# A change to a kernel

A Trainium2 kernel in raw Bass. Each change is traced through the code before it is run; then its result is given, and at the end why.

## The inputs

From the reference program:

~~~python
kernel_name = 'mk_xattn_ffn_d1_seqx_r8_694b48'
~~~

The reference program's inputs, by name, type and shape:

~~~text
x: float32 [8, 256, 128]
ctx_2048: float32 [8, 512, 256]
L0_xattn_w_qkv: float32 [384, 128]
L0_xattn_w_proj: float32 [128, 128]
L0_xattn_b_proj: float32 [128]
L0_ffn_conf_w: float32 [8, 128]
L0_ffn_conf_b: float32 [8]
L0_ffn_gate_w: float32 [8, 512, 128]
L0_ffn_up_w: float32 [8, 512, 128]
L0_ffn_down_w: float32 [8, 128, 512]
L0_ffn_wealth: float32 [8]
~~~

## The kernel

This version passes the check below.

~~~python
from contextlib import ExitStack
import numpy as np
import concourse.bass as bass
from concourse import mybir
F32 = mybir.dt.float32
F32R = mybir.dt.float32r
I32 = mybir.dt.int32
ALU = mybir.AluOpType
ACT = mybir.ActivationFunctionType
AX = mybir.AxisListType
P = 128
B, N, C = 8, 256, 128
NC_ = 512
HEADS, D = 16, 8
QT = N // P
CT = NC_ // P
KT = CT + QT
KEYS = KT * P
TILES = B * QT
G = 4
T = HEADS // G
QUADS = B * T
ROWS = 32
SPLIT = 3 * D
SCALE = float(D) ** -0.5
EPS = 1e-5
E, I = 8, 512
IC = I // P
BANK = 512
def layernorm(vec, act, src, dst, stats, aggr, rstd, done):
    stats_in, aggr_in, std_in, rstd_in, norm_out = done
    def vector_stats():
        for i in range(TILES):
            vec.bn_stats(stats[:, i, :], src[:, i, :])\
               .then_inc(stats_in, 1)
        for i in range(TILES):
            vec.wait_ge(stats_in, i + 1)
            vec.bn_aggr(aggr[:, i, :], stats[:, i, :]).then_inc(aggr_in, 1)
    def scalar_std(eps):
        act.wait_ge(aggr_in, TILES)
        act.activation(rstd[:, 0, :], aggr[:, :, 1], ACT.Sqrt, bias=eps, scale=1.0).then_inc(std_in, 1)
    def vector_norm(i, first=False):
        if first:
            vec.wait_ge(std_in, 1)
            vec.reciprocal(rstd[:, 1, :], rstd[:, 0, :]).then_inc(rstd_in, 1)
            vec.wait_ge(rstd_in, 1)
        vec.tensor_scalar(dst[:, i, :], src[:, i, :], aggr[:, i, 0:1], rstd[:, 1, i:i + 1],
                          ALU.subtract, ALU.mult).then_inc(norm_out, 1)
    return vector_stats, scalar_std, vector_norm
def project(nc, m, d):
    with ExitStack() as ctx:
        sem = lambda name: ctx.enter_context(nc.semaphore(name))
        x_in, w_in = sem("x_in"), sem("w_in")
        ident_zero, ident_done, const_done = sem("ident_zero"), sem("ident_done"), sem("const_done")
        ln = [sem(n) for n in ("ln1_stats", "ln1_aggr", "ln1_std", "ln1_rstd", "ln1_norm")]
        xt_filled, xt_copied = sem("xt_filled"), sem("xt_copied")
        qkv_filled, qkv_copied = sem("qkv_filled"), sem("qkv_copied")
        bias_filled, bias_copied = sem("bias_filled"), sem("bias_copied")
        stats = ctx.enter_context(nc.sbuf_tensor("ln1_stats_sb", [P, TILES, 6], F32))
        aggr = ctx.enter_context(nc.sbuf_tensor("ln1_aggr_sb", [P, TILES, 2], F32))
        rstd = ctx.enter_context(nc.sbuf_tensor("ln1_rstd_sb", [P, 2, TILES], F32))
        xn = ctx.enter_context(nc.sbuf_tensor("xn", [P, TILES, C], F32))
        xnT = ctx.enter_context(nc.sbuf_tensor("xnT", [P, 2, P], F32))
        wqkv = ctx.enter_context(nc.sbuf_tensor("wqkv", [P, 3 * C], F32))
        xt_ps = [ctx.enter_context(nc.psum_tensor(f"xt_ps{i}", [P, BANK], F32)) for i in range(2)]
        qkv_ps = [ctx.enter_context(nc.psum_tensor(f"qkv_ps{i}", [P, BANK], F32)) for i in range(2)]
        block = ctx.enter_context(nc.Block())
        @block.sync
        def _(sp):
            sp.dma_start(m.x[:], d["x"].rearrange("b (t p) c -> p (b t) c", p=P)).then_inc(x_in, 16)
            sp.dma_start(wqkv[:], d["w_qkvT"]).then_inc(w_in, 16)
            sp.dma_start(m.wproj[:], d["w_projT"]).then_inc(w_in, 16)
            sp.dma_start(m.bproj[:], d["b_proj"].rearrange("(a c) -> a c", a=1)).then_inc(w_in, 16)
            for b in range(B):
                sp.dma_start(m.context[:, b * CT:(b + 1) * CT, :],
                             d["ctx"][b].rearrange("(t p) f -> p t f", p=P)).then_inc(m.context_in[b], 16)
            for w, src in ((m.gate, "gateT"), (m.up, "upT")):
                sp.dma_start(w[:], d[src].rearrange("e p i -> p e i")).then_inc(m.gate_up_in, 16)
        @block.gpsimd
        def _(pool):
            pool.memset(m.ident[:], 0.0).then_inc(ident_zero, 1)
            pool.memset(m.ones[:], 1.0).then_inc(const_done, 1)
            pool.memset(m.eps[:], EPS).then_inc(const_done, 1)
            pool.wait_ge(ident_zero, 1)
            pool.affine_select(out=m.ident[:], in_=m.ident[:], compare_op=ALU.not_equal, fill=1.0, base=0,
                               pattern=[[-1, P]], channel_multiplier=1).then_inc(ident_done, 1)
            pool.wait_ge(ident_done, 1)
            pool.tensor_copy(m.ident_r[:], m.ident[:]).then_inc(ident_done, 1)
            pool.memset(m.key_rows[:, :, :, :, SPLIT:SPLIT + 2].bitcast(F32), 1.0).then_inc(const_done, 1)
            pool.memset(m.key_rows[:, :, :, :, SPLIT + 2:ROWS].bitcast(F32), 0.0).then_inc(const_done, 1)
            pool.memset(m.query_rows[:, :, :, :, SPLIT:ROWS].bitcast(F32), 0.0).then_inc(const_done, 1)
            pool.memset(m.value_cols[:, :, :, :, D:D + 1], 1.0).then_inc(const_done, 1)
            pool.memset(m.value_cols[:, :, :, :, D + 1:ROWS], 0.0).then_inc(const_done, 1)
        @block.vector
        def _(vec):
            vector_stats, _, vector_norm = layernorm(vec, None, m.x, xn, stats, aggr, rstd, ln)
            vec.wait_ge(x_in, 16)
            vector_stats()
            vector_norm(0, first=True)
            vector_norm(1)
            vec.wait_ge(bias_filled, 1)
            vec.tensor_copy(m.bias[:], xt_ps[0][:, 0:C]).then_inc(bias_copied, 1)
            for i in range(TILES):
                if i + 2 < TILES:
                    vector_norm(i + 2)
                vec.wait_ge(xt_filled, i + 1)
                if i >= 2:
                    vec.wait_ge(qkv_filled, i - 1)
                vec.tensor_copy(xnT[:, i % 2, :], xt_ps[i % 2][:, 0:P]).then_inc(xt_copied, 1)
            vec.wait_ge(bias_copied, 1)
            vec.tensor_tensor(m.x[:], m.x[:], m.bias[:].unsqueeze(1).to_broadcast([P, TILES, C]), ALU.add)
        @block.scalar
        def _(act):
            _, scalar_std, _ = layernorm(None, act, m.x, xn, stats, aggr, rstd, ln)
            act.wait_ge(const_done, 2)
            scalar_std(m.eps[:])
            for i in range(TILES):
                act.wait_ge(qkv_filled, i + 1)
                act.activation(m.qkv[:, i, 0:C], qkv_ps[i % 2][:, 0:C], ACT.Copy, scale=SCALE)
                act.activation(m.qkv[:, i, C:3 * C], qkv_ps[i % 2][:, C:3 * C], ACT.Copy).then_inc(qkv_copied, 1)
        @block.tensor
        def _(pe):
            pe.wait_ge(w_in, 48)
            pe.wait_ge(const_done, 1)
            pe.matmul(xt_ps[0][:, 0:C], m.ones[0:1, :], m.bproj[0:1, :], start=True, stop=True).then_inc(bias_filled, 1)
            pe.wait_ge(ident_done, 1)
            for i in range(TILES + 1):
                if i < TILES:
                    pe.wait_ge(ln[4], i + 1)
                    if i == 0:
                        pe.wait_ge(bias_copied, 1)
                    if i >= 2:
                        pe.wait_ge(xt_copied, i - 1)
                    pe.transpose(xt_ps[i % 2][:, 0:P], xn[:, i, :], m.ident[:]).then_inc(xt_filled, 1)
                if i >= 1:
                    j = i - 1
                    pe.wait_ge(xt_copied, j + 1)
                    if j >= 2:
                        pe.wait_ge(qkv_copied, j - 1)
                    pe.matmul(qkv_ps[j % 2][:, 0:3 * C], xnT[:, j % 2, :], wqkv[:], start=True, stop=True)\
                      .then_inc(qkv_filled, 1)
UNIT_BANKS = 2
UNITS = KT
MAXES = 3 * G
EARLY = 3 * MAXES // 4
SHIFT_SLOT, OUT_SLOT, ATTN_SLOT, KEYS_SLOT, QUERIES_SLOT = 2, 3, 4, 4, 5
PV_SLOTS = [(), (0,), (1,), (2,), (3, 4), (5,)]
def attend(nc, m, d):
    with ExitStack() as ctx:
        sem = lambda name: ctx.enter_context(nc.semaphore(name))
        high_ready = sem("high_ready")
        rows_ready = sem("rows_ready")
        values_ready = sem("values_ready")
        keys_filled, keys_copied = sem("keys_filled"), sem("keys_copied")
        plain_copied = sem("plain_copied")
        max_filled, max_done = sem("max_filled"), sem("max_done")
        negmax_ready = sem("negmax_ready")
        shifted_filled, shifted_copied = sem("shifted_filled"), sem("shifted_copied")
        exp_filled, exp_done = sem("exp_filled"), sem("exp_done")
        pv_filled, pv_copied = sem("pv_filled"), sem("pv_copied")
        out_filled, out_done = sem("out_filled"), sem("out_done")
        attnT_filled, attnT_copied = sem("attnT_filled"), sem("attnT_copied")
        proj_filled, proj_done = sem("proj_filled"), sem("proj_done")
        blocks_zero = sem("blocks_zero")
        chain = sem("chain")
        rsum_ready = sem("rsum_ready")
        max_part = ctx.enter_context(nc.sbuf_tensor("max_part", [P, 2, G, 2, QT], F32))
        rowmax = ctx.enter_context(nc.sbuf_tensor("rowmax", [P, 2, G, QT], F32))
        plain = [ctx.enter_context(nc.sbuf_tensor(f"plain{i}", [P, G, N], F32R)) for i in range(2)]
        shifted = [ctx.enter_context(nc.sbuf_tensor(f"shifted{i}", [P, G, N], F32R)) for i in range(2)]
        probs = [ctx.enter_context(nc.sbuf_tensor(f"probs{i}", [P, KT, G, N], F32)) for i in range(2)]
        pv_sb = ctx.enter_context(nc.sbuf_tensor("pv_sb", [P, N], F32))
        rsum = ctx.enter_context(nc.sbuf_tensor("rsum", [P, 2, QT, G, 1], F32))
        attn = ctx.enter_context(nc.sbuf_tensor("attn", [P, QT, C], F32))
        attnT = ctx.enter_context(nc.sbuf_tensor("attnT", [P, QT, P], F32))
        exp_ps = [ctx.enter_context(nc.psum_tensor(f"exp_ps{i}", [P, UNIT_BANKS * BANK], F32)) for i in range(2)]
        max_ps = [ctx.enter_context(nc.psum_tensor(f"max_ps{i}", [P, BANK], F32)) for i in range(2)]
        pv_ps = ctx.enter_context(nc.psum_tensor("pv_ps", [P, BANK], F32))
        shared_ps = ctx.enter_context(nc.psum_tensor("shared_ps", [P, BANK], F32))
        shared_r = shared_ps[:].bitcast(F32R)
        block = ctx.enter_context(nc.Block())
        def steps(engine, step):
            for s in range(3):
                step(Step(0, s))
            with engine.Fori(0, B - 2) as b:
                for r in range(3, T + 3):
                    step(Step(b, r))
            for b in range(B - 2, B):
                for r in range(3, T + 3):
                    step(Step(b, r))
        class Step:
            def __init__(self, b, r):
                self.b, self.r, self.s = b, r, b * T + r
                inner = not isinstance(b, int)
                self.transposes = inner or self.s + 3 < QUADS
                self.early_maxes = inner or self.s + 2 < QUADS
                self.maxes = inner or self.s + 1 < QUADS
                self.scores = inner or self.s < QUADS
                self.product = inner or 1 <= self.s <= QUADS
                self.output = inner or 2 <= self.s < QUADS + 2
                self.transpose_out = r == T + 1
                self.project = r == T + 2
        @block.gpsimd
        def _(pool):
            heads = lambda ap: ap.rearrange("p k (g d) -> p k g d", d=D)
            def fill_rows(b, t, values):
                cols = lambda first: slice(first + G * D * t, first + G * D * (t + 1))
                ctx_k = heads(m.context[:, bass.ts(b, CT), cols(0)])
                own_k = heads(m.qkv[:, bass.ts(b, QT), cols(C)])
                own_q = heads(m.qkv[:, bass.ts(b, QT), cols(0)])
                kr, qr = m.key_rows[:, t], m.query_rows[:, t]
                for src, dst in ((ctx_k, kr[:, 0:CT]), (own_k, kr[:, CT:KT])):
                    pool.tensor_copy(dst[:, :, :, 0:D], src).then_inc(high_ready, 1)
                    pool.tensor_copy(dst[:, :, :, 2 * D:3 * D], src).then_inc(high_ready, 1)
                pool.tensor_copy(qr[:, :, :, 0:D], own_q).then_inc(high_ready, 1)
                pool.tensor_copy(qr[:, :, :, D:2 * D], own_q).then_inc(high_ready, 1)
                values()
                pool.tensor_tensor(kr[:, 0:CT, :, D:2 * D], ctx_k, kr[:, 0:CT, :, 0:D], ALU.subtract)\
                    .then_inc(rows_ready, 1)
                pool.tensor_tensor(kr[:, CT:KT, :, D:2 * D], own_k, kr[:, CT:KT, :, 0:D], ALU.subtract)\
                    .then_inc(rows_ready, 1)
                pool.tensor_tensor(qr[:, :, :, 2 * D:3 * D], own_q, qr[:, :, :, 0:D], ALU.subtract)\
                    .then_inc(rows_ready, 1)
            def fill_values(b, t):
                cols = lambda first: slice(first + G * D * t, first + G * D * (t + 1))
                pool.tensor_copy(m.value_cols[:, t, 0:CT, :, 0:D], heads(m.context[:, bass.ts(b, CT), cols(C)]))\
                    .then_inc(values_ready, 1)
                pool.tensor_copy(m.value_cols[:, t, CT:KT, :, 0:D], heads(m.qkv[:, bass.ts(b, QT), cols(2 * C)]))\
                    .then_inc(values_ready, 1)
            for half in plain + shifted:
                pool.memset(half[:].bitcast(F32), 0.0).then_inc(blocks_zero, 1)
            for b in range(B):
                pool.wait_ge(m.context_in[b], 16)
            def fill_quad(b, t):
                s = b * T + t
                def values():
                    if not (isinstance(b, int) and t == 0):
                        if not isinstance(b, int):
                            pool.wait_ge(pv_filled, s - T)
                        pool.wait_ge(high_ready, s * 6 + 6)
                        fill_values(b if t else b - 1, (t - 1) % T)
                    else:
                        pool.wait_ge(high_ready, 6)
                fill_rows(b, t, values)
            for t in range(T):
                fill_quad(0, t)
            with pool.Fori(1, B) as b:
                for t in range(T):
                    pool.wait_ge(shifted_filled, b * T + (t - T + 1))
                    fill_quad(b, t)
            pool.wait_ge(pv_filled, QUADS - T)
            fill_values(B - 1, T - 1)
        @block.scalar
        def _(act):
            def copy_keys(s, t, half):
                act.wait_ge(keys_filled, s * 2 + (half + 1))
                cols = slice(half * BANK, min((half + 1) * BANK, KEYS))
                act.activation(m.keys[:, t, cols], shared_r[:, 0:cols.stop - cols.start], ACT.Copy)\
                   .then_inc(keys_copied, 1)
                for g in range(G if half else 0):
                    rows = slice(ROWS * g, ROWS * g + SPLIT)
                    act.activation(plain[t % 2][rows, g, :], shared_r[rows, N:2 * N], ACT.Copy)\
                       .then_inc(plain_copied, 1)
            def copy_shifted(s, parity):
                act.wait_ge(shifted_filled, s + 1)
                for g in range(G):
                    rows = slice(ROWS * g, ROWS * (g + 1))
                    act.activation(shifted[parity][rows, g, :], shared_r[rows, 0:N], ACT.Copy)\
                       .then_inc(shifted_copied, 1)
            def step(g):
                b, r, s = g.b, g.r, g.s
                for u in range(UNITS):
                    if u == SHIFT_SLOT and g.maxes:
                        copy_shifted(s + 1, (r + 1) % 2)
                    if u == ATTN_SLOT and g.transpose_out:
                        act.wait_ge(attnT_filled, b + 1)
                        act.activation(attnT[:], shared_ps[:, 0:QT * P].rearrange("p (q n) -> p q n", n=P), ACT.Copy)\
                           .then_inc(attnT_copied, 1)
                    if u == KEYS_SLOT and g.transposes:
                        copy_keys(s + 3, (r + 3) % T, 0)
                    if u == QUERIES_SLOT and g.transposes:
                        copy_keys(s + 3, (r + 3) % T, 1)
                    if g.scores:
                        if u == 0 and (g.output or r >= 2):
                            act.wait_ge(pv_filled, s - 1)
                        act.wait_ge(exp_filled, s * UNITS + (u + 1))
                        act.activation(probs[r % 2][:, u], exp_ps[u % 2][:].rearrange("p (g n) -> p g n", n=N),
                                       ACT.Exp).then_inc(exp_done, 1)
                    if u == 0 and g.output:
                        act.wait_ge(pv_filled, s - 1)
                        if r > 2:
                            act.wait_ge(out_filled, s - 2)
                        act.activation(pv_sb[:], pv_ps[:, 0:N], ACT.Copy).then_inc(pv_copied, 1)
            act.wait_ge(blocks_zero, 4)
            for q in range(2):
                copy_keys(q, q, 0)
                copy_keys(q, q, 1)
            copy_shifted(0, 0)
            copy_keys(2, 2, 0)
            copy_keys(2, 2, 1)
            steps(act, step)
        @block.vector
        def _(vec):
            def reduce_unit(s, w, par):
                g, part = divmod(w, 3)
                vec.wait_ge(max_filled, s * MAXES + (w + 1))
                if part < 2:
                    out, bank = max_part[:, par, g, 0, part:part + 1], max_ps[w % 2][:]
                else:
                    out, bank = max_part[:, par, g, 1, :], max_ps[w % 2][:].rearrange("p (q n) -> p q n", n=N)
                vec.reduce_max(out, bank, axis=AX.X).then_inc(max_done, 1)
            def negate_max(s, t, par):
                slot = lambda n: m.query_rows[:, t, :, :, n].rearrange("p q g -> p g q")
                vec.wait_ge(max_done, s * MAXES + MAXES)
                vec.tensor_tensor(rowmax[:, par], max_part[:, par, :, 0], max_part[:, par, :, 1], ALU.max)\
                   .then_inc(chain, 1)
                vec.wait_ge(chain, s * 2 + 1)
                vec.tensor_scalar(slot(SPLIT), rowmax[:, par], -1.0, None, ALU.mult).then_inc(chain, 1)
                vec.wait_ge(chain, s * 2 + 2)
                vec.scalar_tensor_tensor(slot(SPLIT + 1), rowmax[:, par], -1.0, slot(SPLIT), ALU.mult, ALU.subtract)\
                   .then_inc(negmax_ready, 1)
            def normalize(g):
                t, par = (g.r - 2) % T, g.r % 2
                quad_out = shared_ps[:, 0:QT * P].rearrange("p (q g k) -> p q g k", q=QT, g=G)
                vec.wait_ge(out_filled, g.s - 1)
                vec.reciprocal(rsum[:, par], quad_out[:, :, :, D:D + 1]).then_inc(rsum_ready, 1)
                vec.wait_ge(rsum_ready, g.s - 1)
                if g.project:
                    vec.wait_ge(attnT_filled, g.b + 1)
                vec.tensor_tensor(attn[:, :, G * D * t:G * D * (t + 1)].rearrange("p q (g k) -> p q g k", g=G),
                                  quad_out[:, :, :, 0:D], rsum[:, par].to_broadcast([P, QT, G, D]), ALU.mult)\
                   .then_inc(out_done, 1)
            def step(g):
                b, r, s = g.b, g.r, g.s
                if g.maxes:
                    reduce_unit(s + 1, EARLY, (r + 1) % 2)
                if g.project:
                    vec.wait_ge(proj_filled, b + 1)
                    vec.tensor_tensor(m.x[:, bass.ts(b, QT), :],
                                      shared_ps[:, 0:QT * C].rearrange("p (q c) -> p q c", c=C),
                                      m.x[:, bass.ts(b, QT), :], ALU.add).then_inc(proj_done, 1)
                if g.maxes:
                    for w in range(EARLY + 1, MAXES):
                        reduce_unit(s + 1, w, (r + 1) % 2)
                    negate_max(s + 1, (r + 1) % T, (r + 1) % 2)
                for w in range(EARLY):
                    if g.early_maxes:
                        reduce_unit(s + 2, w, r % 2)
                    if w == EARLY // 3 and g.output:
                        normalize(g)
            for w in range(MAXES):
                reduce_unit(0, w, 0)
            negate_max(0, 0, 0)
            for w in range(EARLY):
                reduce_unit(1, w, 1)
            steps(vec, step)
        @block.tensor
        def _(pe):
            def transpose_rows(s, t, half):
                if half == 0:
                    pe.wait_ge(rows_ready, s * 3 + 3)
                else:
                    pe.wait_ge(keys_copied, s * 2 + 1)
                for k in range(4 * half, 4 * half + 4):
                    tile = m.key_rows[:, t, k] if k < KT else m.query_rows[:, t, k - KT]
                    mm = pe.transpose(shared_r[:, (k % 4) * P:(k % 4 + 1) * P],
                                      tile.rearrange("p g k -> p (g k)"), m.ident_r[:])
                mm.then_inc(keys_filled, 1)
            def max_unit(s, w, t, wait=True):
                g, part = divmod(w, 3)
                if w == 0:
                    pe.wait_ge(keys_copied, s * 2 + 2)
                    pe.wait_ge(plain_copied, s * G + G)
                if wait:
                    pe.wait_ge(max_done, s * MAXES + (w - 1))
                if part < 2:
                    mm = pe.matmul(max_ps[w % 2][:], plain[t % 2][:, g, part * P:(part + 1) * P],
                                   m.keys[:, t, 0:NC_], start=True, stop=True)
                else:
                    for q in range(QT):
                        mm = pe.matmul(max_ps[w % 2][:, q * N:(q + 1) * N],
                                       plain[t % 2][:, g, q * P:(q + 1) * P], m.keys[:, t, NC_:KEYS],
                                       start=True, stop=True)
                mm.then_inc(max_filled, 1)
            def shift_rows(s, t):
                pe.wait_ge(negmax_ready, s + 1)
                for q in range(QT):
                    mm = pe.transpose(shared_r[:, q * P:(q + 1) * P],
                                      m.query_rows[:, t, q].rearrange("p g k -> p (g k)"), m.ident_r[:])
                mm.then_inc(shifted_filled, 1)
            def exp_unit(s, u, t, par, wait=True):
                if u == 0:
                    pe.wait_ge(shifted_copied, s * G + G)
                if wait:
                    pe.wait_ge(exp_done, s * UNITS + (u - 1))
                for half in range(UNIT_BANKS):
                    mm = pe.matmul(exp_ps[u % 2][:, half * BANK:(half + 1) * BANK], m.keys[:, t, u * P:(u + 1) * P],
                                   shifted[par][:, 2 * half:2 * half + 2, :], start=True, stop=True)
                mm.then_inc(exp_filled, 1)
            def pv_tile(s, k, t, par):
                if k == 0:
                    pe.wait_ge(exp_done, s * UNITS + UNITS)
                    pe.wait_ge(values_ready, s * 2 + 2)
                    pe.wait_ge(pv_copied, s)
                for g in range(G):
                    mm = pe.matmul(pv_ps[ROWS * g:ROWS * (g + 1), 0:N], m.value_cols[:, t, k, g, :],
                                   probs[par][:, k, g, :], start=(k == 0), stop=(k == KT - 1))
                if k == KT - 1:
                    mm.then_inc(pv_filled, 1)
            def step(g):
                b, r, s = g.b, g.r, g.s
                t, par = r % T, r % 2
                t1, t2 = (r + 1) % T, (r + 2) % T
                units = [(s + 1, w, t1) for w in range(EARLY, MAXES)] if g.maxes else []
                units += [(s + 2, w, t2) for w in range(EARLY)] if g.early_maxes else []
                def next_max():
                    if units:
                        max_unit(*units.pop(0))
                for u in range(UNITS):
                    next_max()
                    if u == 0 and g.project:
                        pe.wait_ge(attnT_copied, b + 1)
                        if g.early_maxes:
                            pe.wait_ge(plain_copied, s * G + 3 * G)
                        for q in range(QT):
                            mm = pe.matmul(shared_ps[:, q * C:(q + 1) * C], attnT[:, q, :], m.wproj[:],
                                           start=True, stop=True)
                        mm.then_inc(proj_filled, 1)
                    if u == SHIFT_SLOT and g.maxes:
                        if g.early_maxes:
                            pe.wait_ge(keys_copied, s * 2 + 6)
                            pe.wait_ge(plain_copied, s * G + 3 * G)
                        else:
                            pe.wait_ge(out_done, s - 2)
                        if g.project:
                            pe.wait_ge(proj_done, b + 1)
                        shift_rows(s + 1, t1)
                    if u == OUT_SLOT and g.output:
                        if g.maxes:
                            pe.wait_ge(shifted_copied, s * G + 2 * G)
                        else:
                            pe.wait_ge(out_done, s - 2)
                        pe.wait_ge(pv_copied, s - 1)
                        for q in range(QT):
                            mm = pe.transpose(shared_ps[:, q * P:(q + 1) * P], pv_sb[:, q * P:(q + 1) * P], m.ident[:])
                        mm.then_inc(out_filled, 1)
                    if u == ATTN_SLOT and g.transpose_out:
                        pe.wait_ge(out_done, s - 1)
                        for q in range(QT):
                            mm = pe.transpose(shared_ps[:, q * P:(q + 1) * P], attn[:, q, :], m.ident[:])
                        mm.then_inc(attnT_filled, 1)
                    if g.scores:
                        exp_unit(s, u, t, par, wait=r > 0 or u >= 2)
                    if u == KEYS_SLOT and g.transposes:
                        if g.output:
                            pe.wait_ge(out_done, s - 1)
                        else:
                            pe.wait_ge(shifted_copied, s * G + 2 * G)
                        if g.transpose_out:
                            pe.wait_ge(attnT_copied, b + 1)
                        transpose_rows(s + 3, (r + 3) % T, 0)
                    if u == QUERIES_SLOT and g.transposes:
                        transpose_rows(s + 3, (r + 3) % T, 1)
                    next_max()
                    if g.product:
                        for k in PV_SLOTS[u]:
                            pv_tile(s - 1, k, (r - 1) % T, 1 - par)
            transpose_rows(0, 0, 0)
            transpose_rows(0, 0, 1)
            for q in range(1, 2):
                pe.wait_ge(keys_copied, 2)
                pe.wait_ge(plain_copied, G)
                transpose_rows(q, q, 0)
                transpose_rows(q, q, 1)
            for w in range(MAXES):
                max_unit(0, w, 0, wait=w >= 2)
            pe.wait_ge(keys_copied, 4)
            pe.wait_ge(plain_copied, 2 * G)
            shift_rows(0, 0)
            pe.wait_ge(shifted_copied, G)
            transpose_rows(2, 2, 0)
            transpose_rows(2, 2, 1)
            for w in range(EARLY):
                max_unit(1, w, 1)
            steps(pe, step)
class Memory:
    def __init__(self, nc, ctx):
        sb = lambda name, shape, dt=F32: ctx.enter_context(nc.sbuf_tensor(name, shape, dt))
        self.x = sb("x", [P, TILES, C])
        self.context = sb("context", [P, B * CT, 2 * C])
        self.qkv = sb("qkv", [P, TILES, 3 * C])
        self.key_rows = sb("key_rows", [P, T, KT, G, ROWS], F32R)
        self.query_rows = sb("query_rows", [P, T, QT, G, ROWS], F32R)
        self.value_cols = sb("value_cols", [P, T, KT, G, ROWS])
        self.keys = sb("keys", [P, T, KEYS], F32R)
        self.wproj = sb("wproj", [P, C])
        self.bproj = sb("bproj", [1, C])
        self.bias = sb("bias", [P, C])
        self.ones = sb("ones", [P, P])
        self.eps = sb("eps_sb", [P, 1])
        self.ident = sb("ident", [P, P])
        self.ident_r = sb("ident_r", [P, P], F32R)
        self.gate, self.up = sb("gate", [P, E, I]), sb("up", [P, E, I])
        self.gate_up_in = ctx.enter_context(nc.semaphore("gate_up_in"))
        self.context_in = [ctx.enter_context(nc.semaphore(f"context_in{b}")) for b in range(B)]
def build(nc, d, out):
    with ExitStack() as ctx:
        m = Memory(nc, ctx)
        project(nc, m, d)
        attend(nc, m, d)
        experts(nc, m, d, out)
CHUNK = 4
CHUNKS = TILES // CHUNK
def experts(nc, m, d, out):
    with ExitStack() as ctx:
        sem = lambda name: ctx.enter_context(nc.semaphore(name))
        sb = lambda name, shape, dt=F32: ctx.enter_context(nc.sbuf_tensor(name, shape, dt))
        psum = lambda name: ctx.enter_context(nc.psum_tensor(name, [P, BANK], F32))
        ln = [sem(n) for n in ("ln2_stats", "ln2_aggr", "ln2_std", "ln2_rstd", "ln2_norm")]
        router_in, down_in, mask_zero, mask_ready = sem("router_in"), sem("down_in"), sem("mask_zero"), sem("mask_ready")
        ht_filled, ht_copied = sem("ht_filled"), sem("ht_copied")
        const_filled, const_copied = sem("const_filled"), sem("const_copied")
        logits_filled, logits_done, conf_done = sem("logits_filled"), sem("logits_done"), sem("conf_done")
        gap_ready, weights_done = sem("gap_ready"), sem("weights_done")
        route = sem("route")
        gate_filled, up_filled = sem("gate_filled"), sem("up_filled")
        silu_done, act_done = sem("silu_done"), sem("act_done")
        y_filled, y_done = sem("y_filled"), sem("y_done")
        stored = sem("stored")
        stats, aggr, rstd = sb("ln2_stats_sb", [P, TILES, 6]), sb("ln2_aggr_sb", [P, TILES, 2]), sb("ln2_rstd_sb", [P, 2, TILES])
        h = sb("h", [P, TILES, C])
        hT = sb("hT", [P, TILES * P])
        down = sb("down", [P, E, IC, C])
        conf_w = sb("conf_w", [P, E])
        conf_rows = sb("conf_rows", [1, 2 * E])
        conf_all = sb("conf_all", [P, 2, E])
        earlier = sb("earlier", [P, E, E])
        z, bids = sb("z", [P, TILES, E]), sb("bids", [P, TILES, E])
        pair, pair2 = sb("pair", [P, TILES, E, E]), sb("pair2", [P, TILES, E, E])
        rank = sb("rank", [P, TILES, E])
        top = sb("top", [P, 2, TILES, E])
        picked = sb("picked", [P, 2, TILES, E])
        best = sb("best", [P, 2, TILES, 1])
        gap, weight = sb("gap", [P, 2, TILES, 1]), sb("weight", [P, 2, TILES, 1])
        combine = sb("combine", [P, TILES, E])
        silu = sb("silu", [P, 2, BANK])
        act_T = sb("act_T", [P, 2, IC, BANK])
        t_ps = [psum(f"t_ps{i}") for i in range(2)]
        gate_ps, up_ps = [psum(f"gate_ps{i}") for i in range(2)], [psum(f"up_ps{i}") for i in range(2)]
        y_ps = [psum(f"y_ps{i}") for i in range(2)]
        block = ctx.enter_context(nc.Block())
        @block.sync
        def _(sp):
            sp.dma_start(conf_w[:], d["conf_wT"]).then_inc(router_in, 16)
            sp.dma_start(conf_rows[:, 0:E], d["conf_b"].rearrange("(a e) -> a e", a=1)).then_inc(router_in, 16)
            sp.dma_start(conf_rows[:, E:2 * E], d["wealth"].rearrange("(a e) -> a e", a=1)).then_inc(router_in, 16)
            sp.dma_start(down[:], d["downT"].rearrange("e (c p) h -> p e c h", p=P)).then_inc(down_in, 16)
            sp.wait_ge(y_done, CHUNKS * E * CHUNK)
            sp.dma_start(out.rearrange("b (t p) c -> p (b t) c", p=P), m.x[:]).then_inc(stored, 16)
            sp.wait_ge(stored, 16)
        @block.gpsimd
        def _(pool):
            pool.memset(earlier[:], 1.0).then_inc(mask_zero, 1)
            pool.wait_ge(mask_zero, 1)
            pool.affine_select(out=earlier[:], in_=earlier[:], compare_op=ALU.is_gt, fill=0.0, base=0,
                               pattern=[[1, E], [-1, E]], channel_multiplier=0).then_inc(mask_ready, 1)
        @block.scalar
        def _(act):
            _, scalar_std, _ = layernorm(None, act, m.x, h, stats, aggr, rstd, ln)
            scalar_std(m.eps[:])
            for k in range(CHUNKS):
                act.wait_ge(ht_filled, k + 1)
                act.activation(hT[:, k * BANK:(k + 1) * BANK], t_ps[k % 2][:], ACT.Copy).then_inc(ht_copied, 1)
            act.wait_ge(logits_done, 1)
            act.activation(bids[:], z[:], ACT.Sigmoid).then_inc(conf_done, 1)
            act.wait_ge(gap_ready, 2)
            act.activation(weight[:], gap[:], ACT.Sigmoid).then_inc(weights_done, 1)
            with act.Fori(0, CHUNKS) as c:
                for e in range(E):
                    for i in range(IC):
                        n = (c * E + e) * IC + i
                        act.wait_ge(gate_filled, n + 1)
                        if e * IC + i >= 2:
                            act.wait_ge(act_done, n - 1)
                        else:
                            act.wait_ge(act_done, c * (E * IC))
                        act.activation(silu[:, i % 2, :], gate_ps[i % 2][:], ACT.Silu).then_inc(silu_done, 1)
        @block.vector
        def _(vec):
            vector_stats, _, vector_norm = layernorm(vec, None, m.x, h, stats, aggr, rstd, ln)
            vector_stats()
            for i in range(TILES):
                vector_norm(i, first=i == 0)
            vec.wait_ge(const_filled, 1)
            vec.tensor_copy(conf_all[:], t_ps[0][:, 0:2 * E].rearrange("p (k e) -> p k e", e=E)).then_inc(const_copied, 1)
            vec.wait_ge(const_copied, 1)
            vec.wait_ge(logits_filled, 1)
            over_tiles = lambda ap: ap.unsqueeze(1).to_broadcast([P, TILES, E])
            vec.tensor_tensor(z[:], t_ps[1][:, 0:TILES * E].rearrange("p (t e) -> p t e", e=E),
                              over_tiles(conf_all[:, 0, :]), ALU.add).then_inc(logits_done, 1)
            steps = [0]
            def then(op):
                steps[0] += 1
                op.then_inc(route, 1)
                vec.wait_ge(route, steps[0])
            vec.wait_ge(conf_done, 1)
            then(vec.tensor_tensor(bids[:], bids[:], over_tiles(conf_all[:, 1, :]), ALU.mult))
            pairs = [P, TILES, E, E]
            this, other = bids[:].unsqueeze(3).to_broadcast(pairs), bids[:].unsqueeze(2).to_broadcast(pairs)
            vec.wait_ge(mask_ready, 1)
            then(vec.tensor_tensor(pair[:], other, this, ALU.is_equal))
            then(vec.tensor_tensor(pair[:], pair[:], earlier[:].unsqueeze(1).to_broadcast(pairs), ALU.mult))
            then(vec.tensor_tensor(pair2[:], other, this, ALU.is_gt))
            then(vec.tensor_tensor(pair[:], pair[:], pair2[:], ALU.add))
            then(vec.tensor_reduce(rank[:], pair[:], axis=AX.X, op=ALU.add))
            for k in range(2):
                then(vec.tensor_scalar(top[:, k], rank[:], float(k), None, ALU.is_equal))
                then(vec.tensor_tensor(picked[:, k], top[:, k], bids[:], ALU.mult))
                then(vec.tensor_reduce(best[:, k, :, 0], picked[:, k], axis=AX.X, op=ALU.add))
            for k in range(2):
                vec.tensor_tensor(gap[:, k], best[:, k], best[:, 1 - k], ALU.subtract).then_inc(gap_ready, 1)
            vec.wait_ge(weights_done, 1)
            for k in range(2):
                then(vec.tensor_tensor(picked[:, k], top[:, k], weight[:, k].to_broadcast([P, TILES, E]), ALU.mult))
            then(vec.tensor_tensor(combine[:], picked[:, 0], picked[:, 1], ALU.add))
            def product(n, i, act_buf, y_before):
                vec.wait_ge(silu_done, n + 1)
                vec.wait_ge(up_filled, n + 1)
                if i == 0:
                    vec.wait_ge(y_filled, y_before)
                vec.tensor_tensor(act_T[:, act_buf, i, :], up_ps[i % 2][:], silu[:, i % 2, :], ALU.mult)\
                   .then_inc(act_done, 1)
            def add_y(tile0, n, e):
                vec.wait_ge(y_filled, n + 1)
                for k in range(CHUNK):
                    vec.scalar_tensor_tensor(m.x[:, bass.ds(tile0 + k, 1), :].rearrange("p a c -> p (a c)"),
                                             y_ps[e % 2][:, k * C:(k + 1) * C],
                                             combine[:, bass.ds(tile0 + k, 1), e:e + 1].rearrange("p a c -> p (a c)"),
                                             m.x[:, bass.ds(tile0 + k, 1), :].rearrange("p a c -> p (a c)"),
                                             ALU.mult, ALU.add).then_inc(y_done, 1)
            with vec.Fori(0, CHUNKS) as c:
                for e in range(E):
                    n = c * E + e
                    for i in range(IC):
                        product(n * IC + i, i, e % 2, n - 1 if e else c * E)
                    if e:
                        vec.wait_ge(y_done, (n - 1) * CHUNK)
                        add_y(c * CHUNK, n - 1, e - 1)
                vec.wait_ge(y_done, (c * E + (E - 1)) * CHUNK)
                add_y(c * CHUNK, c * E + (E - 1), E - 1)
        @block.tensor
        def _(pe):
            for k in range(CHUNKS):
                pe.wait_ge(ln[4], (k + 1) * CHUNK)
                if k >= 2:
                    pe.wait_ge(ht_copied, k - 1)
                for i in range(CHUNK):
                    mm = pe.transpose(t_ps[k % 2][:, i * P:(i + 1) * P], h[:, k * CHUNK + i, :], m.ident[:])
                mm.then_inc(ht_filled, 1)
            pe.wait_ge(ht_copied, CHUNKS)
            pe.wait_ge(router_in, 48)
            pe.matmul(t_ps[0][:, 0:2 * E], m.ones[0:1, :], conf_rows[0:1, :], start=True, stop=True)\
              .then_inc(const_filled, 1)
            for i in range(TILES):
                mm = pe.matmul(t_ps[1][:, i * E:(i + 1) * E], hT[:, i * P:(i + 1) * P], conf_w[:], start=True, stop=True)
            mm.then_inc(logits_filled, 1)
            pe.wait_ge(m.gate_up_in, 32)
            pe.wait_ge(down_in, 16)
            def hidden(c, e):
                n0 = (c * E + e) * IC
                for i in range(IC):
                    for w, ps, filled, used in ((m.gate, gate_ps, gate_filled, silu_done), (m.up, up_ps, up_filled, act_done)):
                        if e * IC + i >= 2:
                            pe.wait_ge(used, n0 + (i - 1))
                        else:
                            pe.wait_ge(used, c * (E * IC))
                        pe.matmul(ps[i % 2][:], w[:, e, i * P:(i + 1) * P], hT[:, bass.ts(c, BANK)], start=True, stop=True)\
                          .then_inc(filled, 1)
            def output(c, e):
                n = c * E + e
                pe.wait_ge(act_done, n * IC + IC)
                if e >= 2:
                    pe.wait_ge(y_done, (n - 1) * CHUNK)
                else:
                    pe.wait_ge(y_done, c * (E * CHUNK))
                for k in range(CHUNK):
                    for i in range(IC):
                        mm = pe.matmul(y_ps[e % 2][:, k * C:(k + 1) * C], act_T[:, e % 2, i, k * P:(k + 1) * P],
                                       down[:, e, i, :], start=(i == 0), stop=(i == IC - 1))
                mm.then_inc(y_filled, 1)
            with pe.Fori(0, CHUNKS) as c:
                for e in range(E):
                    hidden(c, e)
                    if e:
                        output(c, e - 1)
                output(c, E - 1)
def kernel(x, ctx_2048, L0_xattn_w_qkv, L0_xattn_w_proj, L0_xattn_b_proj, L0_ffn_conf_w, L0_ffn_conf_b,
           L0_ffn_gate_w, L0_ffn_up_w, L0_ffn_down_w, L0_ffn_wealth):
    import concourse.bacc as bacc
    from concourse.bass_utils import run_bass_kernel_spmd
    t = lambda a: np.ascontiguousarray(np.swapaxes(np.asarray(a), -1, -2))
    arrays = {
        "x": np.asarray(x), "ctx": np.asarray(ctx_2048), "w_qkvT": t(L0_xattn_w_qkv),
        "w_projT": t(L0_xattn_w_proj), "b_proj": np.asarray(L0_xattn_b_proj),
        "conf_wT": t(L0_ffn_conf_w), "conf_b": np.asarray(L0_ffn_conf_b), "wealth": np.asarray(L0_ffn_wealth),
        "gateT": t(L0_ffn_gate_w), "upT": t(L0_ffn_up_w), "downT": t(L0_ffn_down_w),
    }
    nc = bacc.Bacc("TRN2", target_bir_lowering=False, num_devices=1)
    d = {k: nc.dram_tensor(f"{k}_dram", a.shape, mybir.dt.from_np(a.dtype), kind="ExternalInput").ap() for k, a in arrays.items()}
    out = nc.dram_tensor("out_dram", (B, N, C), F32, kind="ExternalOutput").ap()
    build(nc, d, out)
    r = run_bass_kernel_spmd(nc, [{f"{k}_dram": a for k, a in arrays.items()}], core_ids=[0])
    return r.results[0]["out_dram"]
~~~

## The check

Each version is built for the chip and then run in the instruction-level simulator with its race detector on. The run must end, and the outputs must be finite and agree with the reference within bounds. A version can fail by a data race, a semaphore race, a deadlock, NaN or inf, wrong values, a read of memory that it has not written, or a refusal by the build. The simulator fills memory that was never written with NaN and refuses most reads of bytes that still belong to an earlier tile.

## Change 1, to the kernel above

~~~diff
--- before.py
+++ after.py
@@ -27,6 +27,9 @@
 E, I = 8, 512
 IC = I // P
 BANK = 512
+def wait_for(engine, sem, value):
+    if not isinstance(value, int) or value > 0:
+        engine.wait_ge(sem, value)
 def layernorm(vec, act, src, dst, stats, aggr, rstd, done):
     stats_in, aggr_in, std_in, rstd_in, norm_out = done
     def vector_stats():
@@ -235,8 +238,7 @@
                 s = b * T + t
                 def values():
                     if not (isinstance(b, int) and t == 0):
-                        if not isinstance(b, int):
-                            pool.wait_ge(pv_filled, s - T)
+                        wait_for(pool, pv_filled, s - T)
                         pool.wait_ge(high_ready, s * 6 + 6)
                         fill_values(b if t else b - 1, (t - 1) % T)
                     else:
@@ -244,7 +246,10 @@
                 fill_rows(b, t, values)
             for t in range(T):
                 fill_quad(0, t)
-            with pool.Fori(1, B) as b:
+            for t in range(T):
+                pool.wait_ge(shifted_filled, t + 1)
+                fill_quad(1, t)
+            with pool.Fori(2, B) as b:
                 for t in range(T):
                     pool.wait_ge(shifted_filled, b * T + (t - T + 1))
                     fill_quad(b, t)
@@ -575,16 +580,16 @@
             act.activation(bids[:], z[:], ACT.Sigmoid).then_inc(conf_done, 1)
             act.wait_ge(gap_ready, 2)
             act.activation(weight[:], gap[:], ACT.Sigmoid).then_inc(weights_done, 1)
-            with act.Fori(0, CHUNKS) as c:
+            def chunk(c):
                 for e in range(E):
                     for i in range(IC):
                         n = (c * E + e) * IC + i
                         act.wait_ge(gate_filled, n + 1)
-                        if e * IC + i >= 2:
-                            act.wait_ge(act_done, n - 1)
-                        else:
-                            act.wait_ge(act_done, c * (E * IC))
+                        wait_for(act, act_done, n - 1 if e * IC + i >= 2 else c * (E * IC))
                         act.activation(silu[:, i % 2, :], gate_ps[i % 2][:], ACT.Silu).then_inc(silu_done, 1)
+            chunk(0)
+            with act.Fori(1, CHUNKS) as c:
+                chunk(c)
         @block.vector
         def _(vec):
             vector_stats, _, vector_norm = layernorm(vec, None, m.x, h, stats, aggr, rstd, ln)
@@ -627,7 +632,7 @@
                 vec.wait_ge(silu_done, n + 1)
                 vec.wait_ge(up_filled, n + 1)
                 if i == 0:
-                    vec.wait_ge(y_filled, y_before)
+                    wait_for(vec, y_filled, y_before)
                 vec.tensor_tensor(act_T[:, act_buf, i, :], up_ps[i % 2][:], silu[:, i % 2, :], ALU.mult)\
                    .then_inc(act_done, 1)
             def add_y(tile0, n, e):
@@ -638,16 +643,19 @@
                                              combine[:, bass.ds(tile0 + k, 1), e:e + 1].rearrange("p a c -> p (a c)"),
                                              m.x[:, bass.ds(tile0 + k, 1), :].rearrange("p a c -> p (a c)"),
                                              ALU.mult, ALU.add).then_inc(y_done, 1)
-            with vec.Fori(0, CHUNKS) as c:
+            def chunk(c):
                 for e in range(E):
                     n = c * E + e
                     for i in range(IC):
                         product(n * IC + i, i, e % 2, n - 1 if e else c * E)
                     if e:
-                        vec.wait_ge(y_done, (n - 1) * CHUNK)
+                        wait_for(vec, y_done, (n - 1) * CHUNK)
                         add_y(c * CHUNK, n - 1, e - 1)
                 vec.wait_ge(y_done, (c * E + (E - 1)) * CHUNK)
                 add_y(c * CHUNK, c * E + (E - 1), E - 1)
+            chunk(0)
+            with vec.Fori(1, CHUNKS) as c:
+                chunk(c)
         @block.tensor
         def _(pe):
             for k in range(CHUNKS):
@@ -670,30 +678,27 @@
                 n0 = (c * E + e) * IC
                 for i in range(IC):
                     for w, ps, filled, used in ((m.gate, gate_ps, gate_filled, silu_done), (m.up, up_ps, up_filled, act_done)):
-                        if e * IC + i >= 2:
-                            pe.wait_ge(used, n0 + (i - 1))
-                        else:
-                            pe.wait_ge(used, c * (E * IC))
+                        wait_for(pe, used, n0 + (i - 1) if e * IC + i >= 2 else c * (E * IC))
                         pe.matmul(ps[i % 2][:], w[:, e, i * P:(i + 1) * P], hT[:, bass.ts(c, BANK)], start=True, stop=True)\
                           .then_inc(filled, 1)
             def output(c, e):
                 n = c * E + e
                 pe.wait_ge(act_done, n * IC + IC)
-                if e >= 2:
-                    pe.wait_ge(y_done, (n - 1) * CHUNK)
-                else:
-                    pe.wait_ge(y_done, c * (E * CHUNK))
+                wait_for(pe, y_done, (n - 1) * CHUNK if e >= 2 else c * (E * CHUNK))
                 for k in range(CHUNK):
                     for i in range(IC):
                         mm = pe.matmul(y_ps[e % 2][:, k * C:(k + 1) * C], act_T[:, e % 2, i, k * P:(k + 1) * P],
                                        down[:, e, i, :], start=(i == 0), stop=(i == IC - 1))
                 mm.then_inc(y_filled, 1)
-            with pe.Fori(0, CHUNKS) as c:
+            def chunk(c):
                 for e in range(E):
                     hidden(c, e)
                     if e:
                         output(c, e - 1)
                 output(c, E - 1)
+            chunk(0)
+            with pe.Fori(1, CHUNKS) as c:
+                chunk(c)
 def kernel(x, ctx_2048, L0_xattn_w_qkv, L0_xattn_w_proj, L0_xattn_b_proj, L0_ffn_conf_w, L0_ffn_conf_b,
            L0_ffn_gate_w, L0_ffn_up_w, L0_ffn_down_w, L0_ffn_wealth):
     import concourse.bacc as bacc
~~~

### Trace

1. The diff, hunk by hunk.
 - New helper `wait_for`: issues `wait_ge` unless the value is a Python int of 0 or less.
 - `values()` in `fill_quad`: the `pv_filled` wait goes through `wait_for`; the test `isinstance(b, int) and t == 0` stays.
 - The Pool loop `Fori(1, B)` becomes an unrolled b = 1 with a Python int, then `Fori(2, B)`. It touches `high_ready`, `values_ready`, `key_rows`, `query_rows`, `value_cols`.
 - The scalar expert loop becomes `chunk(0)` plus `Fori(1, CHUNKS)`; waits on `act_done`.
 - Vector `product`: wait on `y_filled`. Vector loop: same peel, wait on `y_done`.
 - Tensor `hidden`, `output` and loop: same peel, waits on `silu_done`, `act_done`, `y_done`.

2. Does `wait_for` drop a wait that mattered? Semaphores here only count up from zero, so a wait for 0 or less is already satisfied. A non-int value always emits the wait. Nothing is lost through the helper itself.

3. The `pv_filled` values. For b = 0, `s - T` is -4..-1: skipped, as the old `if` did. For b = 1, s = 4..7, so values are 0 (skipped), 1, 2, 3. The old register form at b = 1 gave 0, 1, 2, 3. For b = 2 they are 4..7. Equal to before.

4. The peeled `shifted_filled` wait. Old form at b = 1: `b * T + (t - T + 1)` = t + 1. New form: `t + 1`. Equal: 1, 2, 3, 4.

5. Which branch does `values()` take for `fill_quad(1, 0)`? Previously b was a loop register, so `not (isinstance(b, int) and t == 0)` was true. That path waited `high_ready >= s * 6 + 6` = 30 and called `fill_values(b - 1, 3)` = `fill_values(0, 3)`. Now b is the int 1 and t is 0, so the `else` runs: `pool.wait_ge(high_ready, 6)` and no `fill_values`. Two things vanish: the wait for 30 and the values of quad 3.

6. What did the wait for 30 protect? In `fill_rows`, each quad issues six copies, each adding 1 to `high_ready`: four into `kr[..., 0:D]` and `kr[..., 2*D:3*D]`, two into `qr`. After b = 0 the count can reach 24. `fill_quad(1, 0)` issues copies 25..30, then `values()`, then
 `pool.tensor_tensor(kr[:, 0:CT, :, D:2 * D], ctx_k, kr[:, 0:CT, :, 0:D], ALU.subtract)`.
 It reads `kr[:, 0:CT, :, 0:D]` of t = 0, which copy 25 has just written. The two later subtracts read what copies 27 and 29 wrote.

7. Does `high_ready >= 6` order these? Six was reached by quad 0's own copies, and quad 1's `values()` already waited for 12. So at `fill_quad(1, 0)` the wait passes with none of copies 25..30 complete. Does anything else on Pool intervene? `wait_for` emits nothing (value 0), and `fill_values` is gone. The preceding `shifted_filled >= 1` wait stands before the copies, not after them.

8. Does Pool's queue order close it? The queue issues in order, but issue is not completion. The Trainium skill's GPSIMD engine page states that completion gates whatever waits on the instruction's semaphore and does not hold back the next Pool instruction; its explicit stale-read warning is for partitions served by a different core. Here the same core serves writer and reader, so that warning does not itself condemn the read on silicon. Bass, however, notes that same-engine dependencies often need waits, and this code places such a wait for every other quad: 6 for quad 0, 12, 18, 24, then `s * 6 + 6`. The only unordered write/read pairs by semaphores are the ones at quad 4. With the race detector on, the subtract against copies 25, 27 and 29 is two accesses that nothing orders.

9. The missing `fill_values(0, 3)`. At b = 0, t = 1, 2, 3 the fills are quads 0, 1, 2, so `values_ready` is 6. `fill_quad(1, 1)` fills quad 4 into `value_cols[:, 0]` and brings it to 8. On the tensor engine `pv_tile(3, 0, ...)` waits `values_ready >= 8`, which quad 4's fill meets, and reads `m.value_cols[:, 3, k, g, :]`. Who wrote columns 0:D there? `project` memsets only `D:D+1` and `D+1:ROWS`; nothing has written 0:D for t = 3. The matmul would read memory that was never written, which the check lists as a failure. This needs `exp_done >= 24`, so it comes well after `shifted_filled >= 1`.

10. The final count. Pool calls `fill_values` for quads 0..30 less quad 3, plus quad 31: 31 calls, 62 increments. Quad 31's `pv_tile` waits `31 * 2 + 2` = 64. Nothing else adds to `values_ready`, so the run would hang there if it got that far. Between, a quad s merely waits for quad s + 1's fill, which needs `pv_filled >= s - 2`; no earlier cycle.

11. Scalar `chunk(0)`: n = 0..31; the first two waits were 0 and are skipped; from index 2 the waits are 1, 2, ... as before. In `Fori(1, CHUNKS)` the expressions are unchanged. The count of chunks is 1 + 3 = 4.

12. Vector `chunk(0)`: `product` with e = 0 waits `y_filled` 0 (skipped), e = 1 waits n - 1 = 0 (skipped), e = 2 waits 1. `y_done` before `add_y`: 0 at e = 1 (skipped), 4 at e = 2, and 28 before the last. Same values as the loop at c = 0, and `bass.ds(0 + k, 1)` takes the same columns.

13. Tensor `chunk(0)`: `hidden` skips two zero waits then 1, 2, ...; `output` skips 0 for e = 0, 1, then 4 at e = 2. `bass.ts(0, BANK)` is the slice 0:512. The expert peel preserves every ordering.

14. Weighing. The expert half looks equivalent. The Pool half takes the wrong branch at b = 1, t = 0, with three consequences in time order: the unordered read of just-copied `key_rows`/`query_rows` (met early, as soon as the first shift is filled), the unwritten `value_cols` read at quad 3, and the hang at quad 31. The first is on every schedule, so a data race is forecast; unwritten data or NaN is the runner-up if Pool's own order is accepted by the detector.

Verdict before the run: it fails with a data race (chance of passing: 2 in 100).

### Result

The version failed with a data race.

~~~text
RaceCondition: Single-core race (core 0)
READ(key_rows) without proper synchronization with prior op WRITE(key_rows) which is Pool instruction #63, but this READ is only synchronized with Pool instructions through #57.
Prior Instruction I-432 :  PL TensorCopy wait:S[shifted_filled]>=1 out=[dt.float32r@key_rows_set:[[3072, 128], [32, 16], [1, 8]]] in=[dt.float32@context_set+1024:[[8192, 128], [256, 4], [1, 32]]]  update:S[high_ready]++1
Current Instruction I-439 :  PL TensorTensor wait:S[high_ready]>=6 out=[dt.float32r@key_rows_set+8:[[3072, 128], [32, 16], [1, 8]]] in=[dt.float32@context_set+1024:[[8192, 128], [256, 4], [1, 32]], dt.float32r@key_rows_set:[[3072, 128], [32, 16], [1, 8]]] op=AluOpType.subtract  update:S[rows_ready]++1
~~~

## Trying a fix

Steps 5 to 7 found this fault: I-432 is copy 25 of `fill_quad(1, 0)`, and I-439 is its first subtract, whose wait is only `high_ready` >= 6. The test `isinstance(b, int) and t == 0` must pick out quad 0 alone, restoring the wait for 30 and `fill_values(0, 3)`.

~~~diff
--- before.py
+++ after.py
@@ -238,5 +238,5 @@
                 s = b * T + t
                 def values():
-                    if not (isinstance(b, int) and t == 0):
+                    if not (isinstance(b, int) and s == 0):
                         wait_for(pool, pv_filled, s - T)
                         pool.wait_ge(high_ready, s * 6 + 6)
~~~

Only quad 0 now takes the `else`. Quad 4 waits for `high_ready` >= 30 after its six copies and fills the values of quad 3, so `values_ready` reaches 64 again. Quads 1 to 3 and the register loop keep their path. The dropped waits were all for 0 or less. The remaining risk is a fault in the peeled expert chunks, which the race hid; their counts match the old loop, so it weighs little. Chance of passing: 95 in 100.

The patched version passed the check.

The patched version passed the check, which confirms the test on `s == 0`; it was not run on a chip. The patch cures the fault: it restores a needed wait and a missing fill, adds no order beyond the passing kernel's, and gives up no part of the change. The peeled expert chunks ran only together with the Pool peel, so no run tested them alone. The printed code shows no other place to mend.

## Why change 1 failed

The rule that decides the case comes from the check: a Pool read of what an earlier Pool instruction wrote needs a wait or an explicit drain that orders it after that write, here a wait on `high_ready` whose count covers it. Before the change b was a register at b = 1, so the wait `s * 6 + 6` protected these lines. On a chip one core serves both sides of the reported pair, which leaves that pair unsettled; the missing fill would do harm there by the code's arithmetic (not run).

The trace in hindsight. The forecast was right. Step 5 decided it, and steps 6 and 7 name the reported pair.

Step 3, "values are 0 (skipped)", and step 7, "`wait_for` emits nothing (value 0)", name a call that quad 4 never makes in the failing version: the `else` never calls `wait_for`. Their conclusion, that no wait on `pv_filled` is issued there, holds. Step 13, "`hidden` skips two zero waits", holds for each semaphore only: four are skipped in all, two on `silu_done` and two on `act_done`.

Recounting confirms step 10: 3 + 3 + 24 + 1 = 31 fills, 62 increments, against 64. The unwritten columns of step 9 and this hang were not reached in the failing run; the patched version has neither. The result settles step 14's doubt: the detector does not accept Pool's own order for this pair.

To carry over. When a loop is peeled and its variable becomes a Python int, check every `isinstance(b, int)` test that stood for "first batch", and recount the waits and increments of the branch the peeled pass now takes.
